# A change to a kernel

A Trainium2 kernel in Tile. Each change is traced through the code before it is run; then its result is given, and at the end why.

## The inputs

From the reference program:

~~~python
kernel_name = 'mk_macaron_d2_jaxref_r4_c1d1af'
~~~

The reference program's inputs, by name, type and shape:

~~~text
L0_attn_x: float32 [8, 1024, 256]
L0_attn_Wqkv_w: float32 [768, 256]
L0_attn_Wqkv_b: float32 [768]
L0_attn_out_w: float32 [256, 256]
L0_attn_out_b: float32 [256]
L0_attn_gamma_raw: float32 [16]
L0_ffn_w_gate: float32 [704, 256]
L0_ffn_w_up: float32 [704, 256]
L0_ffn_w_down: float32 [256, 704]
L1_attn_w_q: float32 [256, 256]
L1_attn_w_k: float32 [256, 256]
L1_attn_w_v: float32 [256, 256]
L1_attn_w_o: float32 [256, 256]
L1_attn_gate: float32 [16]
L1_attn_memories: float32 [4, 16, 16, 16]
L1_attn_memory_norms: float32 [4, 16, 16]
L1_ffn_W1: float32 [1024, 256]
L1_ffn_b1: float32 [1024]
L1_ffn_W2: float32 [256, 1024]
L1_ffn_b2: float32 [256]
~~~

## The kernel

This version passes the check below. Parts that the changes do not touch are left out, as marked.

~~~python
from contextlib import ExitStack
from types import SimpleNamespace
import concourse.bass as bass
import concourse.tile as tile
from concourse import mybir
from concourse.masks import make_identity
from concourse._compat import with_exitstack
F32 = mybir.dt.float32
F32R = mybir.dt.float32r
I32 = mybir.dt.int32
AF = mybir.ActivationFunctionType
ALU = mybir.AluOpType
AX = mybir.AxisListType
PSUM = bass.MemoryType.PSUM
P = 128
D = 256
H = 16
HD = 16
HT = 8
G = 4
TG = G * P
# ... lines 22 to 24 left out
FP4_MAGIC = 2.0**22 - 64.0
FP4_LEAST = 1.25 * FP4_MAGIC
# ... lines 27 to 54 left out
):
    nc = tc.nc
    NB, S, _ = x.shape
    NG = NB * S // TG
    GB = S // TG
    CB = S // P
    NI = w_gate.shape[0]
# ... lines 62 to 66 left out
    NHALF = NI // 2
    NW = 2 * NI // P
    x_v = x.rearrange("b s d -> (b s) d").rearrange("(g t p) d -> g p t d", t=G, p=P)
    out_v = out.rearrange("b s d -> (b s) d").rearrange("(g t p) d -> g p t d", t=G, p=P)
    const = ctx.enter_context(tc.tile_pool(name="const", bufs=1))
    xpool = ctx.enter_context(tc.tile_pool(name="xpool", bufs=1))
    xn_pool = ctx.enter_context(tc.tile_pool(name="xn_pool", bufs=1))
    ln_pool = ctx.enter_context(tc.tile_pool(name="ln_pool", bufs=2))
# ... lines 75 to 85 left out
    quarters = [(w_gate, 0), (w_up, 0), (w_gate, NHALF), (w_up, NHALF)]
    def load_rows(eng, n0, n1):
        at, end = n0 * P, n1 * P
        while at < end:
            (w, row), off = quarters[at // NHALF], at % NHALF
            n = min(NHALF - off, end - at)
# ... lines 92 to 105 left out
    X = []
    for g in range(NG):
        xg = xpool.tile([P, G, D], F32, name=f"x_{g}")
        X.append(xg)
# ... lines 110 to 116 left out
    wd_n = raw.tile([P, 2, NI], F32, name="wd_n")
    for g in range(1, NG):
        nc.sync.dma_start(out=X[g], in_=x_v[g])
# ... lines 120 to 147 left out
    ones = const.tile([P, P], F32, name="ones")
    nc.gpsimd.memset(ones, 1.0)
    tri = const.tile([P, P], F32, name="tri")
    nc.gpsimd.affine_select(
        out=tri, in_=ones, pattern=[[1, P]], compare_op=ALU.is_ge, fill=0.0, base=0,
# ... lines 153 to 155 left out
    nc.gpsimd.affine_select(
        out=blk8, in_=ones[:, 0:HT], pattern=[[-HD, HT]], compare_op=ALU.is_ge, fill=0.0, base=0,
# ... lines 158 to 164 left out
    nc.vector.tensor_reduce(
        pm, blk8.rearrange("p (h e) -> p e h", e=2), AX.X, ALU.add
# ... lines 167 to 169 left out
        def pin(ins):
            e = ins.ins.engine
            if e in last:
                tc.add_manual_dep(
                    ins.ins, last[e].name,
                    mybir.DependencyInfo(
                        mybir.DependencyClass.NoSync, mybir.DependencyReason.DATA
                    ),
                    reason="order",
                )
            if not loose:
                last[e] = ins.ins
            return ins
# ... lines 183 to 189 left out
    pin, behind = order_keeper()
    def tile_stats(xt, mv):
        st = ln_pool.tile([P, 6], F32, tag="ln_s1", name="ln_s1")
        pin(nc.vector.bn_stats(out=st, in_=xt))
        pin(nc.vector.bn_aggr(out=mv, in_=st))
    def norm_terms(mv, r, b):
        n = mv.shape[1]
        va = ln_pool.tile([P, n], F32, tag="ln_va", name="ln_va", bufs=1)
        def seed():
            pin(nc.vector.tensor_scalar(va, mv[:, :, 1], LN_EPS, None, ALU.add))
# ... lines 200 to 204 left out
            pin(nc.vector.tensor_scalar(b, mv[:, :, 0], -1.0, None, ALU.mult))
# ... lines 206 to 211 left out
    def statistics(sizes, dues):
        mv = ln_pool.tile([P, NG * G, 2], F32, tag="ln_mv", name="ln_mv")
        lr = ln_pool.tile([P, NG * G], F32, tag="ln_r", name="ln_r")
        lb = ln_pool.tile([P, NG * G], F32, tag="ln_b", name="ln_b")
        def work(g0, size):
            out = []
            for n in range(G * g0, G * (g0 + size)):
                out.append(lambda n=n: tile_stats(X[n // G][:, n % G, :], mv[:, n, :]))
            n = slice(G * g0, G * (g0 + size))
            terms = []
            def term(k):
                if not terms:
                    terms.extend(norm_terms(mv[:, n, :], lr[:, n], lb[:, n]))
# ... lines 225 to 228 left out
        for size in sizes:
            size = min(size, NG - g0)
# ... lines 231 to 238 left out
            begun, g0 = due, g0 + size
        def advance(u):
            for share in plan.get(u, ()):
                share()
        def normalize(dst, g, only=None, pin=lambda ins: ins, apart=False):
            def centred(j):
                n = G * g + j
                pin(
                    nc.scalar.activation(
                        dst[:, j, :], X[g][:, j, :], AF.Identity, bias=lb[:, n : n + 1]
                    )
                )
            def scaled(j):
                n = G * g + j
                pin(
                    nc.scalar.activation(
                        dst[:, j, :], dst[:, j, :], AF.Copy, scale=lr[:, n : n + 1]
                    )
                )
            tiles = range(G) if only is None else (only,)
            if apart:
                for j in tiles:
                    centred(j)
            for j in tiles:
                if not apart:
                    centred(j)
                scaled(j)
        return SimpleNamespace(
            mv=mv, lr=lr, first=first, advance=advance, normalize=normalize
        )
# ... lines 269 to 275 stand in the diff
            (GB + 3, 3, 4, NG), [max(0, G * (g - GB) - 4) for g in range(NG)]
        ),
    }
    begun = {}
    def begin(kind, left):
        if kind not in begun:
            ln = statistics(*PLANS[kind])
            begun[kind] = [ln, list(ln.first)]
        ln, shares = begun[kind]
        for _ in range(-(-len(shares) // left)):
            shares.pop(0)()
        if left == 1:
            xn = xn_pool.tile([P, G, D], F32, tag="xn", name="xn")
            ln.normalize(xn, 0)
            begun[kind] = (ln, xn)
    def fp4_scale(v, pool, mul, pin):
        vb = v.rearrange("p (b k) -> p b k", k=16)
        np_, nb, _ = vb.shape
        am = pool.tile([P, nb], F32, tag="q_am", name="q_am")[:np_]
        pin(nc.vector.tensor_reduce(am, vb, AX.X, ALU.max, apply_absolute_value=True))
        sc = pool.tile([P, nb], F32, tag="q_sc", name="q_sc")[:np_]
        pin(nc.vector.tensor_scalar(sc, am, -1.0 / 6.0, -1e-12, ALU.mult, ALU.min))
        rs = pool.tile([P, nb], F32, tag="q_rs", name="q_rs")[:np_]
        pin(nc.vector.tensor_scalar(rs, sc, -FP4_TIE, None, ALU.mult))
        pin(nc.vector.reciprocal(rs, rs))
        pin(mul.tensor_tensor(vb, vb, rs[:, :, None].to_broadcast([np_, nb, 16]), ALU.mult))
        return sc
    def fp4_round(v, sc, pool, mul, pin):
        vb = v.rearrange("p (b k) -> p b k", k=16)
        np_, nb, _ = vb.shape
        mg = pool.tile([P, nb * 16], F32, tag="q_mg", name="q_mg")[:np_]
        nc.scalar.activation(mg, v, AF.Abs, scale=FP4_MAGIC)
        pin(nc.vector.scalar_tensor_tensor(v, mg, FP4_LEAST, v, ALU.max, ALU.add))
        pin(nc.vector.scalar_tensor_tensor(v, mg, FP4_LEAST, v, ALU.max, ALU.subtract))
        pin(mul.tensor_tensor(vb, vb, sc[:, :, None].to_broadcast([np_, nb, 16]), ALU.mult))
    def transpose_group(src, dst, psum, tag, both_act=False, pin=lambda ins: ins):
        for k in range(2):
            pt = psum.tile([P, TG], F32, tag=tag, name="pt")
            for j in range(G):
                pin(
                    nc.tensor.transpose(
                        pt[:, j * P : (j + 1) * P], src[:, j, k * P : (k + 1) * P], ident
                    )
                )
            if k == 0 or both_act:
                nc.scalar.copy(dst[:, k, :], pt)
            else:
                pin(nc.vector.tensor_copy(dst[:, k, :], pt))
    def fp4_first(xn, mg, pool):
        v = xn.rearrange("p t d -> p (t d)")
        vb = v.rearrange("p (b k) -> p b k", k=16)
        nb = G * D // 16
        wide = [P, nb, 16]
        am = pool.tile([P, nb], F32, tag="q0_am", name="q_am")
        pin(nc.vector.tensor_reduce(am, vb, AX.X, ALU.max, apply_absolute_value=True))
        sc = pool.tile([P, nb], F32, tag="q0_sc", name="q_sc")
        pin(nc.vector.tensor_scalar(sc, am, -1.0 / 6.0, -1e-12, ALU.mult, ALU.min))
        rs = pool.tile([P, nb], F32, tag="q0_rs", name="q_rs")
# ... lines 334 to 345 stand in the diff
    with (
        tc.tile_pool(name="prep_ps", bufs=2, space=PSUM, side="right") as prep_ps,
        tc.tile_pool(name="prep_pq", bufs=1, space=PSUM, side="right") as prep_pq,
        tc.tile_pool(name="prep_q", bufs=2, side="right") as prep_q,
    ):
        qp0 = prep_pq.tile([P, 2, 512], F32, name="qp0")
        mg0 = prep_pq.tile([P, 1024], F32, name="mg0")
        mg1 = prep_pq.tile([P, 1024], F32, name="mg1")
        A0.dec = w_a0.tile([P, 4, 4, P], F32, name="dec")
        A0.gq = w_a0.tile([P, 2, P], F32, name="gq")
        A0.gk = w_a0.tile([P, H], F32, name="gk")
        A0.gs = w_a0.tile([P, 2], F32, name="gs")
        ea = prep_q.tile([P, H + 2], F32, name="ea", bufs=1)
        def log_decays():
            pin(nc.scalar.activation(gsig, gsig, AF.Sigmoid))
            pin(nc.scalar.activation(ea, A0.lng, AF.Abs))
            pin(nc.scalar.activation(ea, ea, AF.Exp, scale=-1.0))
            pin(nc.scalar.activation(ea, ea, AF.Ln, bias=1.0))
        ii = prep_q.tile([P, P], I32, name="ii", bufs=1)
        df = prep_q.tile([P, P], F32, name="df", bufs=1)
        nc.gpsimd.iota(ii, pattern=[[1, P]], base=0, channel_multiplier=-1)
        nc.gpsimd.tensor_copy(df, ii)
        nc.gpsimd.tensor_scalar(df, df, 0.0, 1.0, ALU.max, ALU.mult)
        ii2 = prep_q.tile([P, P], I32, name="ii2", bufs=1)
        tf = prep_q.tile([P, P], F32, name="tf", bufs=1)
        nc.gpsimd.iota(ii2, pattern=[[1, P]], base=1, channel_multiplier=0)
        nc.gpsimd.tensor_copy(tf, ii2)
        ii3 = prep_q.tile([P, 1], I32, name="ii3", bufs=1)
        sf = prep_q.tile([P, 1], F32, name="sf", bufs=1)
        nc.gpsimd.iota(ii3, pattern=[[0, 1]], base=P - 1, channel_multiplier=-1)
        nc.gpsimd.tensor_copy(sf, ii3)
        def factors():
            pin(nc.vector.scalar_tensor_tensor(A0.lng, A0.lng, 0.0, ea, ALU.min, ALU.subtract))
            pin(nc.scalar.activation(A0.gk, A0.lng[:, 0:H], AF.Exp, scale=sf))
            pin(nc.scalar.activation(A0.gs, A0.lng[:, H : H + 2], AF.Exp, scale=float(P)))
            for m in range(2):
                pin(
                    nc.scalar.activation(
                        A0.gq[:, m, :], tf, AF.Exp, scale=A0.lng[:, H + m : H + m + 1]
                    )
                )
        def decays(heads):
            for h in heads:
                pin(
                    nc.scalar.activation(
                        A0.dec[:, h % HT // 2, h // HT * 2 + h % 2, :], df, AF.Exp,
                        scale=A0.lng[:, h : h + 1],
                    )
                )
        def scale_part(v, bank, at, cuts):
# ... lines 396 to 399 left out
            pin(nc.vector.tensor_reduce(am, vb, AX.X, ALU.max, apply_absolute_value=True))
# ... lines 401 to 404 left out
            sc = prep_q.tile([P, nb], F32, tag="q_sc", name="q_sc", bufs=3)
            pin(nc.scalar.copy(sc, sp))
            out = []
            for b0, b1 in zip(cuts, cuts[1:]):
# ... lines 409 to 414 left out
                def magnitude(mg, part=part):
                    nm = 16 * (part.stop - part.start)
                    pin(
                        nc.scalar.activation(
                            mg[:, :nm], v[:, 16 * part.start : 16 * part.stop], AF.Abs,
                            scale=FP4_MAGIC,
                        )
                    )
                def round_part(mg, part=part, wide=wide):
                    vp = v[:, 16 * part.start : 16 * part.stop]
                    mg = mg[:, : 16 * wide[1]]
                    for op in (ALU.add, ALU.subtract):
                        pin(nc.vector.scalar_tensor_tensor(vp, mg, FP4_LEAST, vp, ALU.max, op))
                    pin(
                        nc.gpsimd.tensor_tensor(
                            vb[:, part], vb[:, part], sc[:, part, None].to_broadcast(wide),
# ... lines 431 to 433 left out
                out.append((magnitude, round_part))
# ... lines 435 to 437 left out
        def weights_turn(n0, n1):
            pts = []
            for k in range(2):
# ... lines 441 to 448 left out
                pts.append(pt)
# ... lines 450 to 453 left out
        ln = statistics(*PLANS["start"])
# ... lines 455 to 459 left out
        for share in ln.first:
            share()
        xn = xn_pool.tile([P, G, D], F32, tag="xn", name="xn")
        ln.normalize(xn, 0, pin=pin, apart=True)
        round_a(mg0)
        copied_a = weights_turn(0, 3)
        round_b(mg1)
        factors()
        decays(range(0, 3))
        ((mag_x, round_x),) = scale_part(
            xn.rearrange("p t d -> p (t d)"), 0, 128, (0, G * D // 16)
        )
        decays(range(3, 8))
        mag_x(mg0)
        copied_a()
        copied_b = weights_turn(3, 6)
        (mag_c, round_c), (mag_d, round_d) = scale_part(rows(6, NW), 1, 128, (0, 48, 80))
        decays(range(8, 12))
        mag_c(mg1)
        copied_b()
        round_x(mg0)
        mag_d(mg0)
        decays(range(12, H))
        for k in range(2):
            pt = prep_ps.tile([P, TG], F32, tag="pt", name="pt")
            for j in range(G):
                pin(
                    nc.tensor.transpose(
                        pt[:, j * P : (j + 1) * P], xn[:, j, k * P : (k + 1) * P], ident
                    )
                )
            pin(nc.scalar.copy(xt_0[:, k, :], pt))
        round_c(mg1)
        copied_c = weights_turn(6, 9)
# ... lines 494 to 499 stand in the diff
        wd_sc[c] = fp4_scale(wd_n[:, c, :], raw, nc.gpsimd, pin)
    def prep_down(c):
        fp4_round(wd_n[:, c, :], wd_sc.pop(c), raw, nc.gpsimd, pin)
    def prep_down_turn(ps, tag):
        for i, (k0, kn) in enumerate(DCH):
            pt = ps.tile([P, D], F32, tag=tag, name="ptd")
            for c in range(2):
                pin(
                    nc.tensor.transpose(
                        pt[:kn, c * P : (c + 1) * P], wd_n[:, c, k0 : k0 + kn], ident
                    )
                )
            pin(nc.scalar.copy(wd[:kn, i, :], pt[:kn, :]))
    def load_a0():
        A0.wqkv = w_a0.tile([P, 2, 3 * D], F32, name="wqkv")
        A0.ow = w_a0.tile([P, 2, D], F32, name="ow")
        A0.bq = w_a0.tile([P, 2], F32, name="bq")
        A0.bk = w_a0.tile([P, 2], F32, name="bk")
        A0.bv = w_a0.tile([P, D], F32, name="bv")
        A0.ob = w_a0.tile([P, D], F32, name="ob")
        nc.sync.dma_start(out=A0.bv, in_=wqkv_b[2 * D : 3 * D].partition_broadcast(P))
        nc.sync.dma_start(out=A0.ob, in_=out_b.partition_broadcast(P))
        A0.bqp = w_a0.tile([P, 2, 2], F32, name="bqp")
        nc.sync.dma_start(out=A0.wqkv, in_=wqkv_t.rearrange("(k p) n -> p k n", p=P))
        nc.sync.dma_start(out=A0.ow, in_=out_w_t.rearrange("(k p) n -> p k n", p=P))
        nc.sync.dma_start(out=A0.bq, in_=wqkv_b[0:D].rearrange("(m p) -> p m", p=P))
        nc.sync.dma_start(out=A0.bk, in_=wqkv_b[D : 2 * D].rearrange("(m p) -> p m", p=P))
    def prep_decay(r):
        for me in range(4):
# ... lines 529 to 535 left out
    def prep_ternary(w, raw_w, prep, ps, tag):
# ... lines 537 to 540 left out
        def sums():
            pin(
                nc.vector.tensor_reduce(
                    ab, raw_w.rearrange("p k n -> p (k n)"), AX.X, ALU.add,
# ... lines 545 to 547 left out
        def total():
            pa = ps.tile([P, 1], F32, tag=tag, name="pa")
            pin(nc.tensor.matmul(pa, lhsT=ones, rhs=ab, start=True, stop=True))
            pin(nc.vector.tensor_scalar(rc, pa, 1.0 / (P * n), 1e-8, ALU.mult, ALU.max))
            pin(nc.vector.reciprocal(rc, rc))
        def rounded(q):
# ... lines 554 to 558 left out
            pin(
                nc.vector.scalar_tensor_tensor(
                    w[:, part, :].rearrange("p k n -> p (k n)"), wf, 0.5, lo,
                    ALU.is_gt, ALU.subtract,
# ... lines 563 to 576 left out
                    memb[:, c, :, e, :], mem_d[:, c], pm[:, e : e + 1], 1.0, ALU.mult, ALU.mult
                )
        nc.gpsimd.memset(nrmb, 0.0)
        nc.gpsimd.memset(dblk, 0.0)
        for c in range(2):
            nc.gpsimd.tensor_copy(dblk[:, c, c * HT : (c + 1) * HT], blk8)
            for m in range(NM):
                nc.gpsimd.tensor_scalar(
                    nrmb[:, c, :, c, m, :], blk8.rearrange("p (r e) -> p r e", e=2),
                    nrm_d[:, c, m : m + 1], 1.0, ALU.mult, ALU.mult,
                )
        nc.vector.tensor_scalar(gneg, gsig, -1.0, 1.0, ALU.mult, ALU.add)
        nc.vector.tensor_copy(
            gsr.rearrange("p r c e -> p c r e"),
            gsig.rearrange("p (c r e) -> p c r e", c=2, e=2),
        )
    def ffn_fp4(prepare, after):
        with ExitStack() as st:
            lnp = st.enter_context(tc.tile_pool(name="f0_ln", bufs=2))
            hp = st.enter_context(tc.tile_pool(name="f0_h", bufs=3))
            ps_t = st.enter_context(tc.tile_pool(name="f0_pt", bufs=2, space=PSUM))
            ps_h = st.enter_context(tc.tile_pool(name="f0_ph", bufs=2, space=PSUM))
            ps_o = st.enter_context(tc.tile_pool(name="f0_po", bufs=1, space=PSUM))
            ps_q = st.enter_context(tc.tile_pool(name="f0_pq", bufs=1, space=PSUM))
            xts, hs, hts = {}, {}, {}
            raw_w_stack, raw_w = ExitStack(), {}
            ln, xts[0] = begun.pop("fp4")
            qp = ps_q.tile([P, 1024], F32, name="qp")
            def norm(g, tiles):
                if 0 in tiles:
# ... lines 607 to 612 stand in the diff
            def scale(v, pool, at):
                vb = v.rearrange("p (b k) -> p b k", k=16)
                _, nb, _ = vb.shape
                am, sp = qp[:, at : at + nb], qp[:, at + nb : at + 2 * nb]
                pin(nc.vector.tensor_reduce(am, vb, AX.X, ALU.max, apply_absolute_value=True))
                pin(nc.vector.tensor_scalar(sp, am, -1.0 / 6.0, -1e-12, ALU.mult, ALU.min))
                rs = pool.tile([P, nb], F32, tag="q_rs", name="q_rs")
                pin(nc.vector.tensor_scalar(rs, sp, -FP4_TIE, None, ALU.mult))
                pin(nc.vector.reciprocal(rs, rs))
                sc = pool.tile([P, nb], F32, tag="q_sc", name="q_sc")
                copies.append(lambda: pin(nc.scalar.copy(sc, sp)))
                pin(
                    nc.gpsimd.tensor_tensor(
                        vb, vb, rs[:, :, None].to_broadcast([P, nb, 16]), ALU.mult
                    )
                )
                return sc
            def magnitudes(v, mg):
                pin(nc.scalar.activation(mg, v, AF.Abs, scale=FP4_MAGIC))
            def round_(v, sc, mg):
                for op in (ALU.add, ALU.subtract):
                    pin(nc.vector.scalar_tensor_tensor(v, mg, FP4_LEAST, v, ALU.max, op))
                vb = v.rearrange("p (b k) -> p b k", k=16)
                pin(
                    nc.gpsimd.tensor_tensor(
                        vb, vb, sc[:, :, None].to_broadcast(list(vb.shape)), ALU.mult
                    )
                )
            def turn_products(xn):
                xt = lnp.tile([P, 2, TG], F32, tag="xt", name="xt")
                pts = []
                for k in range(2):
# ... lines 645 to 651 left out
                    pts.append(pt)
# ... lines 653 to 656 left out
            def products(i, q, of_up, ps):
                g, j = divmod(i, G)
                for k in range(2):
                    pin(
                        nc.tensor.matmul(
                            ps,
                            lhsT=xts[g][:, k, j * P : (j + 1) * P],
                            rhs=wgu[:, k, (2 * q + of_up) * NHALF : (2 * q + of_up + 1) * NHALF],
# ... lines 665 to 668 left out
            def gated(h, q, pg, pu):
                sg = hp.tile([P, NHALF], F32, tag="sg", name="sg")
                pin(nc.scalar.activation(sg, pg, AF.Silu))
                pin(
                    nc.vector.tensor_tensor(
                        h[:, q * NHALF : (q + 1) * NHALF], sg, pu, ALU.mult
                    )
                )
            def turn(i):
                h, _ = hs.pop(i)
                ht = hp.tile([P, len(DCH), P], F32, tag="ht", name="ht", bufs=HT_BUFS)
# ... lines 680 to 689 left out
            def down(i, ps=ps_o, tag="po"):
                g, j = divmod(i, G)
                ht = hts.pop(i)
# ... lines 693 to 701 left out
                        )
                    )
                pin(
                    nc.vector.scalar_tensor_tensor(
                        X[g][:, j, :], po, 0.5, X[g][:, j, :], ALU.mult, ALU.add
                    )
                )
            def prepared(i):
                if i in (1, 3):
                    prep_down_scale(i // 2)
                elif i in (2, 4):
                    prep_down(i // 2 - 1)
                if i == DOWN:
                    raw_stack.close()
                    load_a0()
                if i % G == 3 and i < 5 * G and i > G:
                    prep_decay(i // G - 1)
                for k, i0 in enumerate((7, 27)):
                    w = (w1, w2)[k]
                    if i == i0:
                        pool = raw_w_stack.enter_context(tc.tile_pool(name="raw_w", bufs=1))
                        raw_w[0] = pool.tile(list(w.shape), F32, name="raw_w")
                        nc.sync.dma_start(
                            out=raw_w[0], in_=(w1_t, w2_t)[k].rearrange("(k p) n -> p k n", p=P)
                        )
                        raw_w[1] = prep_ternary(w, raw_w[0], pool, ps_t, "pt")
                    if i0 < i <= i0 + 16 and i % G == i0 % G:
                        raw_w[1][(i - i0) // G - 1]()
                    if i == i0 + 16:
                        raw_w_stack.close()
# ... lines 732 to 740 stand in the diff
                    copied()
                for q in range(2):
                    if i < NT:
                        pg = ps_h.tile([P, NHALF], F32, tag="pg", name="pg", bufs=1)
                        pu = ps_h.tile([P, NHALF], F32, tag="pu", name="pu")
                        products(i, q, 0, pg)
                        if q == 1 and j == 3 and ahead:
                            xts[g + 1], copied = turn_products(xts[g + 1][0])
                        products(i, q, 1, pu)
                        gated(h, q, pg, pu)
# ... lines 751 to 778 stand in the diff
                        )
                    ln.advance(i)
                    if NT - 18 <= i < NT - 2:
                        begin(after, NT - 2 - i)
                if prepare and i == DOWN:
                    prep_down_turn(ps_t, "pt")
                if prepare and i < DOWN + 3:
                    k = 2 * (i - DOWN)
                    for n in range(max(k, 0), min(k + 2, i - 2)):
                        down(n, *((ps_t, "pt") if n % 2 else ()))
                elif 0 <= i - 3 < NT:
                    down(i - 3)
                if prepare:
                    prepared(i)
    def ffn_ternary(last, after=None):
        with ExitStack() as st:
            lnp = st.enter_context(tc.tile_pool(name="f1_ln", bufs=2))
            hp = st.enter_context(tc.tile_pool(name="f1_h", bufs=2))
            tp = st.enter_context(tc.tile_pool(name="f1_t", bufs=4))
            ps_t = st.enter_context(tc.tile_pool(name="f1_pt", bufs=2, space=PSUM))
            ps_h = st.enter_context(tc.tile_pool(name="f1_ph", bufs=4, space=PSUM))
            ps_o = st.enter_context(tc.tile_pool(name="f1_po", bufs=2, space=PSUM))
            xns, xts, hs = {}, {}, {}
            ln, xns[0] = begun.pop("ternary")
            loose.append("ternary")
            def norm(g):
                xn = xn_pool.tile([P, G, D], F32, tag="xn", name="xn")
                for j in range(G):
                    n = G * g + j
                    pin(
                        nc.vector.tensor_scalar(
                            xn[:, j, :], X[g][:, j, :], ln.mv[:, n, 0:1], ln.lr[:, n : n + 1],
                            ALU.subtract, ALU.mult,
# ... lines 812 to 814 left out
            def biased(j, g):
                xj = X[g][:, j, :]
                pin(nc.vector.tensor_tensor(xj, xj, b2h, ALU.add))
            def norm_turn(g):
                xn = xns.pop(g)
                xh = lnp.tile([P, 2, TG], F32R, tag="xh", name="xh")
                xl = lnp.tile([P, 2, TG], F32R, tag="xl", name="xl")
                for k in range(2):
# ... lines 823 to 828 left out
                    pin(
                        nc.vector.tensor_tensor(
                            xl[:, k, :], pt, xh[:, k, :].bitcast(F32), ALU.subtract
                        )
                    )
                xts[g] = (xh, xl)
            def hidden(g, between):
                xh, xl = xts.pop(g)
                hh = hp.tile([P, NF, TG], F32R, tag="hh", name="hh")
                hl = hp.tile([P, NF, TG], F32R, tag="hl", name="hl")
                for f in range(NF):
# ... lines 840 to 852 left out
                    pin(
                        nc.vector.tensor_tensor(
                            hl[:, f, :], hf, hh[:, f, :].bitcast(F32), ALU.subtract
# ... lines 856 to 861 left out
                hs[g] = (hh, hl)
            def down(g):
                hh, hl = hs.pop(g)
                for j in range(G):
# ... lines 866 to 875 left out
                    pin(
                        nc.vector.scalar_tensor_tensor(
                            X[g][:, j, :], po, 0.5, X[g][:, j, :], ALU.mult, ALU.add
                        )
                    )
                    if last and g == NG - 1:
                        nc.sync.dma_start(out=out_v[g][:, j, :], in_=X[g][:, j, :])
                if last and g < NG - 1:
                    nc.sync.dma_start(out=out_v[g], in_=X[g])
            for g in range(NG + 2):
                between = []
                if g < NG:
                    norm_turn(g)
                    if g + 1 < NG:
                        between.append(lambda: norm(g + 1))
                    between.append(lambda: ln.advance(g))
                    if after and g >= NG - 6:
                        between.append(lambda: begin(after, NG - g))
                if 0 <= g - 1 < NG:
# ... lines 895 to 898 left out
                if 0 <= g - 2 < NG:
                    down(g - 2)
            loose.pop()
    def score_products(pin, kt, qz, sc, r):
        rows = slice(32 * r, 32 * r + 32)
        for m in range(2):
            pin(
                nc.tensor.matmul(
                    sc[:, m, :], lhsT=kt[rows, m, :], rhs=qz[rows, m], start=True, stop=True
                )
            )
    def weigh_score(pin, sc, weight, ap):
        at = ap.tile([P, 4, P], F32, tag="at", name="at")
        pin(
            nc.vector.tensor_tensor(
                at, sc.rearrange("p m (e t) -> p (m e) t", e=2), weight, ALU.mult
# ... lines 915 to 917 left out
    def spaced_values(pool):
        out = []
        for n in range(4):
            vz = pool.tile([P, HT, 3, HD], F32, name=f"vz_{n}")
            nc.gpsimd.memset(vz[:, :, 1, :], 0.0)
            out.append(vz)
# ... lines 924 to 937 left out
        after = sp.tile([P, 2, 2, HD], F32, tag="state", name="state")
# ... lines 939 to 989 left out
    def attn_decay(after):
        with ExitStack() as st:
            lnp = st.enter_context(tc.tile_pool(name="a0_ln", bufs=2))
# ... lines 993 to 997 left out
            ps_s = st.enter_context(tc.tile_pool(name="a0_ps", bufs=4, space=PSUM))
            ps_m = st.enter_context(tc.tile_pool(name="a0_pm", bufs=2, space=PSUM))
            xns, proj, state, chunk, ys = {}, {}, {}, {}, {}
            ln, xns[0] = begun.pop("decay")
            vzs = spaced_values(vp)
            later = []
            def norm(g):
                xn = xn_pool.tile([P, G, D], F32, tag="xn", name="xn")
                ln.normalize(xn, g)
                xns[g] = xn
            def norm_turn(g):
                xt = lnp.tile([P, 2, TG], F32, tag="xt", name="xt")
                transpose_group(xns.pop(g), xt, ps_b, "pb", both_act=True, pin=pin)
                qz = lnp.tile([P, 2, 2, TG], F32, tag="qz", name="qz")
                qg = lnp.tile([P, 2, TG], F32, tag="qg", name="qg")
                kt = lnp.tile([P, 2, TG], F32, tag="kt", name="kt")
                proj[g] = (xt, qz, qg, kt)
            def project(g, m, of_q, ps=ps_b, tag="pb"):
# ... lines 1016 to 1019 left out
                if not of_q:
                    nc.scalar.activation(
                        kt[:, m, :], pp, AF.Identity, bias=A0.bk[:, m : m + 1], scale=QK_SCALE
                    )
                    return
                for e in range(2):
                    nc.scalar.activation(
                        qz[:, m, e, :], pp, AF.Identity,
                        bias=A0.bqp[:, e, m : m + 1], scale=pm[:, e : e + 1],
# ... lines 1029 to 1040 left out
                later.append(decayed)
# ... lines 1042 to 1083 left out
            n = NG * G
            for i in range(n + 3):
                if i == 0:
                    norm_turn(0)
                    for m in range(2):
                        for of_q in (True, False):
                            project(0, m, of_q, ps_s, "sc")
# ... lines 1091 to 1094 left out
                if i < n and j == 0:
                    pin(
                        nc.gpsimd.tensor_tensor(
                            X[g], X[g], A0.ob[:, None, :].to_broadcast([P, G, D]), ALU.add
                        )
                    )
                if 0 <= a < n:
# ... lines 1102 to 1105 left out
                    for r in range(4):
                        sc = ps_s.tile([P, 2, 2 * P], F32, tag="sc", name="sc")
                        score_products(pin, kt[:, :, cols], qz[:, :, :, cols], sc, r)
                        scs.append(sc)
                if 0 <= b < n:
                    vz_b, ats, before, qg_b = chunk.pop(b)
# ... lines 1112 to 1118 left out
                    ys[b] = yt
                if 0 <= a < n:
                    ats = [weigh_score(pin, scs[r], A0.dec[:, r], ap) for r in range(4)]
                    before = state.pop(a, None)
                    if kd is not None:
                        pst = ps_m.tile([P, 2, 2, HD], F32, tag="pm", name="pst")
                        state_products(pin, kd, vz, pst)
                        kept = None
                        if before is not None:
                            kept = sp.tile([P, 2, 2, HD], F32, tag="kept", name="kept")
                            pin(
                                nc.vector.tensor_tensor(
                                    kept, before,
                                    A0.gs[:, :, None, None].to_broadcast([P, 2, 2, HD]),
                                    ALU.mult,
                                )
                            )
                        state[i] = state_update(pin, pst, kept, sp)
                    chunk[a] = (vz, ats, before, qg)
                ahead = i < n and g + 1 < NG
                if ahead and j == 0:
                    norm_turn(g + 1)
                if i < n:
                    keys(i)
                    if ahead:
                        project(g + 1, j // 2, j % 2 == 0)
                    if j == 3 and g + 2 < NG:
                        norm(g + 2)
                    ln.advance(i)
                if n - 16 <= i < n - 4:
# ... lines 1149 to 1157 stand in the diff
                    yt = ys.pop(c)
                    po = ps_m.tile([P, D], F32, tag="pm", name="po")
                    whole(
                        pin, po,
                        [(yt[:, m, :], A0.ow[:, m, :]) for m in range(2)],
                    )
                    def added(po=po, xc=X[c // G][:, c % G, :]):
                        pin(nc.vector.tensor_tensor(xc, po, xc, ALU.add))
                    later.insert(0, added)
            settle()
    def attn_memory(after):
        with ExitStack() as st:
            lnp = st.enter_context(tc.tile_pool(name="a1_ln", bufs=2))
            bp = st.enter_context(tc.tile_pool(name="a1_b", bufs=GB + 2))
            cp = st.enter_context(tc.tile_pool(name="a1_c", bufs=2))
            ap = st.enter_context(tc.tile_pool(name="a1_at", bufs=5))
            sp = st.enter_context(tc.tile_pool(name="a1_s", bufs=3))
            vp = st.enter_context(tc.tile_pool(name="a1_v", bufs=1))
            ps_s = st.enter_context(tc.tile_pool(name="a1_ps", bufs=4, space=PSUM))
            ps_n = st.enter_context(tc.tile_pool(name="a1_pn", bufs=1, space=PSUM))
            xns, proj, sums, mix, state, chunk, ys = {}, {}, {}, {}, {}, {}, {}
            ksum, carry = {}, {}
            vzs = spaced_values(vp)
            ln, xns[0] = begun.pop("memory")
            NR = 4 * 2 * NM * 2
            NQ = NR + H
            def bank(n, shape, name):
                return ps_n.tile(shape, F32, tag=f"b{n}", name=name)
            def norm(g):
                xn = xn_pool.tile([P, G, D], F32, tag="xn", name="xn")
                ln.normalize(xn, g)
                xns[g] = xn
            def norm_turn(g, banks, both_act=True):
                xt = bp.tile([P, 2, TG], F32, tag="xt", name="xt")
                xn = xns.pop(g)
# ... lines 1193 to 1207 left out
            def project(g, m, of_q, pp):
# ... lines 1209 to 1213 left out
                ee = lnp.tile([P, TG], F32, tag="ee", name="ee")
                nc.scalar.activation(ee, pp, AF.Relu, scale=-1.0)
                nc.scalar.activation(ee, ee, AF.Exp, scale=-1.0)
# ... lines 1217 to 1226 left out
            def running_sum(g, m):
                sk = proj[g][2]
                kc = lnp.tile([P, TG], F32, tag=f"kc_{m}", name="kc", bufs=1)
                pin(
                    nc.vector.tensor_tensor_scan(
                        kc, ones[:, 0:1].to_broadcast([P, TG]), sk[:, m, :],
# ... lines 1233 to 1236 left out
                if (g + 1) % GB:
                    carry[m] = lnp.tile([P, 1], F32, tag=f"carry_{m}", name="carry")
                    nc.gpsimd.tensor_copy(carry[m], kc[:, TG - 1 : TG])
            def divisors(g, pr):
                xt, sq, sk = proj[g]
                for c in range(2):
                    nrm = nrmb[:, c].rearrange("p r c m e -> p (r c m e)")
                    for n, (w, q) in enumerate(
                        ((nrm[:, 0:32], sq[:, c, :]), (nrm[:, 32:64], sq[:, c, :]),
                         (dblk[:, c, :], ksum.pop((g, c))))
# ... lines 1247 to 1262 left out
            def weigh(b):
                gs_ = [sums.pop(b * GB + n) for n in range(GB)]
# ... lines 1265 to 1268 left out
                def total():
# ... lines 1270 to 1273 left out
                    pin(nc.vector.tensor_scalar(sb, ones[:NR, :], tot, None, ALU.mult))
# ... lines 1275 to 1279 left out
                def exponents():
                    mx = cp.tile([P, 8, 2], F32, tag="mx", name="mx")
                    pin(
                        nc.vector.tensor_reduce(
                            mx, lv.rearrange("p a m e -> p a e m"), AX.X, ALU.max
                        )
                    )
                    pin(
                        nc.vector.tensor_tensor(
                            lv, lv, mx[:, :, None, :].to_broadcast(wide), ALU.subtract
# ... lines 1290 to 1292 left out
                def shares():
                    sm = cp.tile([P, 8, 2], F32, tag="sm", name="sm")
                    pin(
                        nc.vector.tensor_reduce(
                            sm, lv.rearrange("p a m e -> p a e m"), AX.X, ALU.add
# ... lines 1298 to 1315 left out
            def keys(i, at):
# ... lines 1317 to 1342 left out
                for e in range(2):
                    nc.scalar.activation(
                        qz[:, :, e, :], sq[:, :, cols], AF.Copy, scale=pm[:, e : e + 1]
# ... lines 1346 to 1371 left out
            n = NG * G
            clamps = []
            held = {}
            for i in range(n + 5):
# ... lines 1376 to 1378 left out
                if i == 0:
                    waiting, late = [], []
                    for u in range(min(GB + 1, NG)):
                        norm_turn(u, (2, 3), False)
                        while late:
                            running_sum(*late.pop(0))
                        if u < GB and u + 1 < NG:
                            xns[u + 1] = xn_pool.tile([P, G, D], F32, tag="xn", name="xn")
                        for v in range(G if u < GB else 1):
                            pp = ps_s.tile([P, TG], F32, tag="sc", name="pq" if v % 2 else "pk")
                            waiting.append((project(u, v // 2, v % 2 == 1, pp), u, v))
                            if u < GB and u + 1 < NG:
                                nv = G * (u + 1) + v
                                pin(
                                    nc.vector.tensor_scalar(
                                        xns[u + 1][:, v, :], X[u + 1][:, v, :],
                                        ln.mv[:, nv, 0:1], ln.lr[:, nv : nv + 1],
                                        ALU.subtract, ALU.mult,
                                    )
                                )
                            if len(waiting) > 1 or u == GB:
                                elu, *at_ = waiting.pop(0)
                                elu()
                                if at_ == [u, 2]:
                                    late.append((u, 1))
                                elif at_[1] % 2 == 0:
                                    running_sum(at_[0], at_[1] // 2)
                        if u:
                            if waiting and waiting[0][1] == u - 1:
                                waiting.pop(0)[0]()
# ... lines 1409 to 1415 left out
                    if NG == GB:
                        clamps += divisors(NG - 1, bank(0, [P, TG], "pr"))
                    while clamps:
                        clamps.pop(0)()
# ... lines 1420 to 1427 left out
                def scored(r):
                    if 0 <= a < n:
                        scs[r] = ps_s.tile([P, 2, 2 * P], F32, tag="sc", name="sc")
# ... lines 1431 to 1472 left out
                divide = j == 3 and t < NG
                if divide:
                    clamps += divisors(t, bank(3, [P, TG], "pr"))
                if 0 <= a < n:
# ... lines 1477 to 1483 left out
                    before = state.pop(a, None)
                    if kd is not None:
                        grown = sp.tile([P, 2, 2, HD], F32, tag="state", name="state")
                        for e_ in range(2):
                            nc.scalar.activation(
                                grown[:, :, e_, :], pst[:, :, e_, :], AF.Copy,
                                scale=pm[:, e_ : e_ + 1],
# ... lines 1491 to 1499 left out
                if "sum" in held:
                    running_sum(*held.pop("sum"))
                if i < n:
                    ln.advance(i)
# ... lines 1504 to 1518 left out
                if 0 <= d < n:
                    y = ys.pop(d).rearrange("p (m h) i -> p m (h i)", m=2)
                    for m in range(2):
                        pin(nc.tensor.transpose(pyt[:, m, :], y[:, m, :], ident))
                if 0 <= c < n:
                    nt, mo_c, rw_c = chunk.pop(c)
# ... lines 1525 to 1545 left out
                if clamps:
                    clamps.pop(0)()
# ... lines 1548 to 1551 left out
                if i < n and last < NG:
# ... lines 1553 to 1558 left out
                def output():
                    yt = ys.pop(e)
                    po = bank(1, [P, D], "po")
                    whole(pin, po, [(yt[:, m, :], wo[:, m, :]) for m in range(2)])
                    xe = X[e // G][:, e % G, :]
# ... lines 1564 to 1572 left out
                if i < n and j == 2 and t + 1 < NG:
# ... lines 1574 to 1580 left out
                if i < n and j == 1 and t + 1 < NG:
# ... lines 1582 to 1585 left out
    attn_decay("fp4")
# ... lines 1587 to 1636 left out
~~~

## The check

Each version is built for the chip and then run in the instruction-level simulator with its race detector on. The run must end, and the outputs must be finite and agree with the reference within bounds. A version can fail by a data race, a semaphore race, a deadlock, NaN or inf, wrong values, a read of memory that it has not written, or a refusal by the build. The simulator fills memory that was never written with NaN and refuses most reads of bytes that still belong to an earlier tile. Tile gives a tile its slot at its first write; tiles of one tag take their slots in the order in which the code first writes them, while other ready work may be reordered; a deadlock over slots is found when the kernel is built. The race detector takes semaphore waits and drains, with what follows from them, as order. Queue order serves between TensorE's matmuls and transposes, except in the row-tile case below; on another engine it does not order a compute instruction's write after an earlier compute instruction's read, whatever the distance. It also counts as data races, when nothing orders them, two engines on one PSUM bank and 32-partition quadrant, reads included; two matmuls from different row tiles of one tiling mode into one bank and quadrant; and two Pool instructions in which different Q7 cores both read or both write the same 16 partitions, the cores being counted from each operand's start partition. A wait on an engine's compute instruction covers its earlier compute instructions. Most reads of SBUF or PSUM bytes last written under another tensor's name are refused, padding included.

## Change 1, to the kernel above

~~~diff
--- before.py
+++ after.py
@@ -269,7 +269,7 @@
     NT = NG * G
     PLANS = {
         "start": ((2, 1, 1, 4, 4, 4), [max(0, G * (g - 1)) for g in range(NG)]),
-        "fp4": ((2, 4, 4, 4, 2), [max(0, G * (g - 1)) for g in range(NG)]),
+        "fp4": ((2, 1, 1, 4, 4, 4), [max(0, G * (g - 1)) for g in range(NG)]),
         "decay": ((2, 2, 4, 4, 4), [max(0, G * g - 5) for g in range(NG)]),
         "ternary": ((2, 2, 4, 4, 4), [max(0, g - 1) for g in range(NG)]),
         "memory": (
@@ -334,12 +334,13 @@
         pin(nc.vector.tensor_scalar(rs, sc, -FP4_TIE, None, ALU.mult))
         pin(nc.vector.reciprocal(rs, rs))
         nc.gpsimd.tensor_tensor(vb, vb, rs[:, :, None].to_broadcast(wide), ALU.mult)
-        nc.scalar.activation(mg, v, AF.Abs, scale=FP4_MAGIC)
+        def magnitudes():
+            nc.scalar.activation(mg, v, AF.Abs, scale=FP4_MAGIC)
         def round_it():
             for op in (ALU.add, ALU.subtract):
                 pin(nc.vector.scalar_tensor_tensor(v, mg, FP4_LEAST, v, ALU.max, op))
             nc.gpsimd.tensor_tensor(vb, vb, sc[:, :, None].to_broadcast(wide), ALU.mult)
-        return round_it
+        return magnitudes, round_it
     wgu = w_f0.tile([P, 2, 2 * NI], F32, name="wgu")
     xt_0 = raw.tile([P, 2, TG], F32, name="xt_0")
     wd = w_f0.tile([P, len(DCH), D], F32, name="wd")
@@ -494,6 +495,7 @@
         round_d(mg0)
         copied_c()
         weights_turn(9, NW)()
+        pin(nc.scalar.activation(ea[:, 0:1], ones[:, 0:1], AF.Silu))
         begun["fp4"] = (ln, xt_0)
     wd_sc = {}
     def prep_down_scale(c):
@@ -607,6 +609,7 @@
                     xts[g] = xn_pool.tile([P, G, D], F32, tag="xn", name="xn")
                 for n in tiles:
                     ln.normalize(xts[g], g, n, pin)
+            halves = []
             copies = []
             DOWN = 5
             HT_BUFS = DOWN if prepare else 3
@@ -732,9 +735,22 @@
                 if i == 44:
                     with behind():
                         prep_memory()
+            xn1 = lnp.tile([P, G, D], F32, tag="xn1", name="xn1", bufs=1)
+            for j in range(G):
+                n = G + j
+                pin(
+                    nc.vector.tensor_scalar(
+                        xn1[:, j, :], X[1][:, j, :], ln.mv[:, n, 0:1], ln.lr[:, n : n + 1],
+                        ALU.subtract, ALU.mult,
+                    )
+                )
+            v1 = xn1.rearrange("p t d -> p (t d)")
+            sc1 = fp4_scale(v1, lnp, nc.gpsimd, pin)
+            xts[1] = (xn1,)
             for i in range(NT + 3):
                 g, j = divmod(i, G)
                 ahead = g + 1 < NG
+                quantize = ahead and g > 0
                 h = hp.tile([P, NI], F32, tag="h", name="h") if i < NT else None
                 if i == 0 and not prepare:
                     xts[0], copied = turn_products(xts[0])
@@ -751,28 +767,40 @@
                     if q == 0:
                         if copies:
                             copies.pop(0)()
-                        if i < NT and j == 1 and ahead:
+                        if i < NT and j == 1 and quantize:
                             norm(g + 1, (2,))
                     elif i < NT and j == 3 and ahead:
                         copied()
-                    if 0 < i <= NT and q == (1 if j == 3 else 0):
+                    if 0 < i < NT and q == (1 if j == 3 else 0):
                         magnitudes(hs[i - 1][0], qp[:, 0:NI])
-                if i < NT and ahead and j < 2:
+                    if i == NT - 1:
+                        half = h[:, q * NHALF : (q + 1) * NHALF]
+                        halves.append((half, scale(half, hp, NI + q * NHALF // 8)))
+                    if i == NT:
+                        half, sc = halves.pop(0)
+                        mg = qp[:, q * NHALF : (q + 1) * NHALF]
+                        magnitudes(half, mg)
+                        round_(half, sc, mg)
+                if i == 0:
+                    mg = lnp.tile([P, G * D], F32, tag="q_mg", name="q_mg", bufs=1)
+                    magnitudes(v1, mg)
+                    round_(v1, sc1, mg)
+                if i < NT and quantize and j < 2:
                     norm(g + 1, ((0, 1), (3,))[j])
-                if i < NT and j == 2 and ahead:
+                if i < NT and j == 2 and quantize:
                     copies.pop(0)()
                     xn, sc = xts[g + 1]
                     v = xn.rearrange("p t d -> p (t d)")
                     mg = lnp.tile([P, G * D], F32, tag="q_mg", name="q_mg", bufs=1)
                     magnitudes(v, mg)
                     round_(v, sc, mg)
-                if 0 < i <= NT:
+                if 0 < i < NT:
                     round_(*hs[i - 1], qp[:, 0:NI])
                 if 0 <= i - 2 < NT:
                     turn(i - 2)
                 if i < NT:
-                    hs[i] = (h, scale(h, hp, NI))
-                    if j == 1 and ahead:
+                    hs[i] = (h, scale(h, hp, NI) if i < NT - 1 else None)
+                    if j == 1 and quantize:
                         xn = xts[g + 1]
                         xts[g + 1] = (
                             xn, scale(xn.rearrange("p t d -> p (t d)"), lnp, NI + 88)
@@ -1149,9 +1177,11 @@
                     begin(after, n - 4 - i)
                 if i == n - 3:
                     mg = lnp.tile([P, 2, TG], F32, tag="kt", name="mg")
-                    round_it = fp4_first(
+                    magnitudes, round_it = fp4_first(
                         begun["fp4"][1], mg.rearrange("p k n -> p (k n)"), cp
                     )
+                if i == n - 2:
+                    magnitudes()
                 if i == n - 1:
                     round_it()
                 if 0 <= c < n:
~~~

### Trace

1. The hunks, in order.
 - PLANS["fp4"]: sizes become (2,1,1,4,4,4). This touches `ln_mv`, `ln_r`, `ln_b` and the timing of the statistics.
 - `fp4_first`: the Abs activation into `mg` moves into a closure `magnitudes`, which is returned with `round_it`.
 - Preparation: a Silu on `ea[:, 0:1]` is added.
 - `ffn_fp4`: a list `halves` is added.
 - Before the loop: tile `xn1` (f0_ln, tag `xn1`, bufs=1, 4096 B per partition) is added. It is normalized on Vector and then passed to `fp4_scale`, with tags `q_am`, `q_sc` and `q_rs` in `lnp`. `quantize = ahead and g > 0` is also added.
 - Loop body: group 1 no longer goes through `norm`. The last tile's `h` is scaled and rounded in two halves, with `qp` columns NI + q*NHALF//8 and tag `q_sc` in `hp`.
 - `attn_decay`: `magnitudes()` is called at i == n-2.

2. Plan. Do the sizes still cover every group in time? The old list sums to 16 and so does the new one. The "start" plan has exactly these sizes and dues, and the first call of `ffn_fp4` runs on it. The first size is still 2, so groups 0 and 1 are measured before the loop. Group 2 is due at 4, and `norm(2,(0,1))` is called at i=4. Group 3 is due at 8, and its `norm` is at i=8. `down` alters group g only from i = 4g+3, after its due 4(g-1). This closes.

3. `fp4_first`. `mg` has tag "kt" in `attn_decay`'s `lnp`, and its first write moves from n-3 to n-2. Does another "kt" tile get in between? `norm_turn(g + 1)` needs `g + 1 < NG` and j == 0, so the last one is at i = n-8. None comes later. `begun["fp4"][1]` exists, because `begin(after, n - 4 - i)` has left == 1 at i = n-5. The order is multiply of `v` at n-3, Abs at n-2, round at n-1. The closures hold the same `mg`, `v` and `sc`. This closes.

4. Silu. It reads `ones`, written by a Pool memset, and writes `ea[:, 0:1]`, whose pool is still open. `factors()` read `ea` earlier on Vector, and Tile tracks that write after read. Both operands are SBUF [P,1] on ScalarE. Nothing reads the result. This closes.

5. `xn1`. Is it written before use, and is it the same value? The Vector op computes (X[1] - mean) * `ln.lr`. `normalize` adds `lb`, formed by `mv[:, :, 0], -1.0 ... ALU.mult`, and then scales by `lr`. These are the same function. All four j are written before `fp4_scale` reads `v1`. `fp4_scale` writes `sc` directly on Vector by `tensor_scalar`, so no deferred copy is needed for `sc1`. The Pool multiply reads SBUF only. At i=0, `magnitudes(v1, mg)` writes all 1024 columns of `mg` and `round_` follows. At i=3, q=1, `turn_products(xts[g + 1][0])` takes `xn1`. The shapes agree.

6. Space. The additions are `xn1` at 4096 B and `q_am` at 2*256 = 512 B. `q_sc` and `q_rs` at 64 columns already exist in `lnp`. The full total cannot be formed from the printed lines, and the growth is small.

7. Geometry of the halves. The passing code places the xn scale at NI+88 right behind the 2*nb columns of `h`, so nb = 44, NI = 704 and NHALF = 352. For a half, nb = 22 and NHALF//8 = 44. Half 0 uses 704..747 of `qp` and half 1 uses 748..791, inside 1024. The magnitudes go to 0..351 and 352..703. There is no overlap, and Tile serializes engines on a shared bank. This closes.

8. `hs` accounting. At i = NT-1, `hs[63] = (h, None)`. At i = 64 the calls under `0 < i < NT` are skipped, and `turn(63)` at i = 65 discards the second member. None is never used.

9. Deferred copies. `scale` returns `sc`, but its bytes are written only by `copies.append(lambda: pin(nc.scalar.copy(sc, sp)))` when that entry is popped. The question is whether each pop precedes the matching `round_`.
 - i=0: the list is empty at q=0 and [h0] at the end.
 - i=1: q=0 pops h0, then `round_(*hs[0], ...)` is correct. The end leaves [h1], since quantize is false.
 - i=2: q=0 pops h1. The j == 2 pop is skipped because quantize is false. The end leaves [h2].
 - i=5 (g=1): q=0 pops h4. The end leaves [h5, x2].
 - i=6: q=0 pops h5 and the j == 2 pop takes x2 before its `round_`. The end leaves [h6].

 The steady state has one entry waiting.

10. The last trips, with NT = 64.
 - i=62: g=15, so ahead is false. The end leaves [h62].
 - i=63, q=0: `copies.pop(0)()` takes h62, then `scale(half, ...)` appends half0. The list is [half0].
 - i=63, q=1: there is no pop, because `if q == 0:` guards it and the `elif` needs ahead. Half1 is appended, giving [half0, half1].
 - i=64, q=0: the pop copies half0's scales, then `halves.pop(0)`, `magnitudes` and `round_(half0)` read a written `sc`.
 - i=64, q=1: `if q == 0:` is false and nothing pops. `half, sc = halves.pop(0)` gives half1. `round_` issues the Pool multiply reading `sc[:, :, None]`, while half1's copy is still in the list.
 - i=65, q=0: the pop finally issues `nc.scalar.copy(sc, sp)`, after its reader in program order.

11. Could some other line write that tile first? `sc` is `pool.tile([P, nb], F32, tag="q_sc")` in `hp`, and the lambda holds its only write. The j == 2 pop needs `i < NT` and quantize, so it cannot fire at i=64. Lines 751 to 778 are all in the diff, so no hidden pop stands between. Tile derives dependencies from program order, so it treats the later copy as a write after the read and cannot move it in front.

12. What does the read meet? The three `q_sc` slots of `hp` were used by earlier h tiles. Half1's tile has had no write when the multiply is traced, and a tile gets its slot at its first write. The read is thus of a tile nobody has written, over bytes that are unwritten or belong to an earlier tile. Finite wrong values are unlikely to come first, since such a read is refused.

13. Weighing. The plan, the deferred magnitudes, the Silu, `xn1` and the `qp` columns all close. The half1 scale read ahead of its copy does not depend on the schedule and occurs in each call of `ffn_fp4`. The expected failure is a read of a never-written `q_sc` tile at i = NT, q = 1. A build refusal over space is a smaller possibility.

Verdict before the run: it reads memory that it has not written, or goes out of bounds (chance of passing: 4 in 100).

### Result

The version read memory that it had not written, or went out of bounds.

~~~text
RuntimeError: Attempt to read data for sbuf tensor q_sc_4504 (id: 658) accessed memory that's potentially conflicting with
  - q_sc_4402 (line 625, id: 644)
~~~

## Trying a fix

Step 10 of the trace found it: q_sc_4504 (id 658) fits half 1's `sc`, multiplied at i = NT, q = 1 before its copy. Line 625, given for q_sc_4402 (id 644), is `sc` in `scale`. The repair pops half 1's copy before its rounding.

~~~diff
--- before.py
+++ after.py
@@ -778,4 +778,6 @@
                         halves.append((half, scale(half, hp, NI + q * NHALF // 8)))
                     if i == NT:
+                        if q == 1:
+                            copies.pop(0)()
                         half, sc = halves.pop(0)
                         mg = qp[:, q * NHALF : (q + 1) * NHALF]
~~~

At i = 64 the list is [half0, half1]; q = 0 pops the first as before, and q = 1 now pops the second before `round_`, leaving the list empty. No tile is added, and three `q_sc` slots hold h62 and both halves. Half 1's `sp` columns 770 to 791 are still intact. A fault later in the run, such as in the second `ffn_fp4` call, could have been hidden, but none shows in the printed code. Chance of passing: 88 in 100.

The patched version passed the check.

The run confirms that popping the second half's copy at i = NT, q = 1 cures the fault; it was simulated, not run on a chip. Every hunk of the change stays, and no order is added beyond the copy that the multiply needs. Draining `copies` in the `if i == NT:` block at q = 0 should serve too (not run): the pop above it has by then taken half 0's copy, and half 1's is the one still waiting. The pass does not test the other hunks one by one.

## Why change 1 failed

The deciding rule, from the check, is that most reads of bytes that still belong to an earlier tile are refused, this multiply's read of `sc` among them, so program order must put the write of `sc` before the multiply. The passing kernel appended one `h` copy per trip, and the q = 0 pop of the next trip issued it before `round_(*hs[i - 1], qp[:, 0:NI])`. A chip would be harmed too (not run): the code makes the multiply use whatever scales the slot held.

The trace in hindsight. The forecast was right. Step 10 decided it, by running the `copies` list through i = 63 and i = 64; steps 11 and 12 ruled out another writer and named the refusal. These three hold. NT = 64 and NG = 16 are inferred, but the fault needs only i = NT-1 and i = NT. Step 1 lists `quantize` under the code before the loop, but it is set on each trip inside it. The last sentence of step 9 leaves out the trips with j == 1 and `quantize`, which end with two entries waiting, as its own line for i = 5 shows; the verdict does not rest on either. Step 2 rested partly on left-out lines, since the code that places the shares of `plan` is not printed. Step 6 could not form the space total; the patched version, which keeps `xn1`, builds and passes, which settles that doubt. The Silu and the moved `magnitudes` pass along with it.

To carry over. When a change splits one deferred write into several, replay the queue over each trip that the change alters, and check that each pop comes before the read of the tile it fills, especially where the pop is guarded by a condition such as `if q == 0:`.
